# A change to a kernel

A Trainium2 kernel in raw Bass. Each change is traced through the code before it is run; then its result is given, and at the end why.

## The kernel

This version passes the check below. Parts that the changes do not touch are left out, as marked.

~~~python
import concourse.bass as bass
from concourse import mybir
from contextlib import ExitStack
P = 128
N = 256
NT = N // P
D = 1024
KC = D // P
HALF = 512
E = 8448
ET = E // P
NH = 64
OO_TILES = 5
BEFORE_OO = 48
HO = list(range(1 + OO_TILES, ET))
OO = list(range(1, 1 + OO_TILES))
LOT = 3
HH_LOT = 2
def lots():
    end = len(HO) - LOT
    parts = [HO[i:i + LOT] for i in range(0, BEFORE_OO, LOT)] + [OO[:LOT], OO[LOT:]]
    parts += [HO[i:i + LOT] for i in range(BEFORE_OO, end, LOT)] + [HO[end:end + 2], HO[end + 2:]]
    parts.insert(HH_LOT, [0])
    return parts
LOTS = lots()
NLOTS = len(LOTS)
EARLY = list(range(1 + OO_TILES))
ENTRY = [len(EARLY) + sum(map(len, LOTS[:g])) for g in range(NLOTS + 1)]
COUNTED = EARLY + [t for lot in LOTS for t in lot if t > OO_TILES]
NTH = {t: i for i, t in enumerate(COUNTED)}
LTH = {t: i for i, t in enumerate(t for lot in LOTS for t in lot)}
LAST_OO = [OO[-1] in lot for lot in LOTS].index(True)
GATHERED = [t for lot in LOTS for t in lot if t != 0]
PLACE = {t: i for i, t in enumerate(GATHERED)}
WSLOTS = 4
NP = 12
NQ = 8
RING = 9
WRING = 6
LRING = 6
SPLIT = 2 * KC
HH = 2 * KC
PLAIN = 3 * KC
JOBS = 4 * KC
CHUNKS = SPLIT + HH + PLAIN + 2 * KC
PACE = [2, 2, 2, 2] + [2, 2, 1, 2, 1] + [2, 2, 2, 2] + [2, 1, 1, 1, 1]
JOBS_IN = [0] * (HH_LOT + 1) + PACE + [0] * (NLOTS - HH_LOT - 1 - len(PACE))
FREED = len(GATHERED) - NP
HN_SLOT = [(FREED + k) % NP for k in range(KC)]
ROW_SLOT = (FREED + KC) % NP
BREP_SLOT = (FREED + KC + NT) % NP
BIASES = 5
LOW0 = 32
NEG = -3.0e38
EPS = 1e-5
TAIL = (1, 0)
FREED_Q = len(GATHERED) - NQ
assert FREED_Q % NQ + 3 <= NQ
assert ROW_SLOT + NT <= NP
def uses_before(q):
    gone = q - WSLOTS
    return gone + 1 if gone < SPLIT + HH + PLAIN else SPLIT + HH + PLAIN + (gone - SPLIT - HH - PLAIN) // 2 + 1
def gnn_block(nc, x, edge_ids, edge_w, weights, bias_rows, w_a, b_a, l1_bias, out):
    f32, f32r, bf16, i32 = mybir.dt.float32, mybir.dt.float32r, mybir.dt.bfloat16, mybir.dt.int32
    ALU = mybir.AluOpType
    ACT = mybir.ActivationFunctionType
    AX = mybir.AxisListType
    h_rows = nc.dram_tensor("h_rows", (N, D), f32, kind="Internal").ap()
    p_ho = nc.dram_tensor("p_ho", (N, D), f32, kind="Internal").ap()
    q_ho = nc.dram_tensor("q_ho", (N, D), f32, kind="Internal").ap()
    p_oo = nc.dram_tensor("p_oo", (N, D), f32, kind="Internal").ap()
    q_oo = nc.dram_tensor("q_oo", (N, D), f32, kind="Internal").ap()
    by_tile = lambda t: t.rearrange("(a p) d -> p a d", p=P)
    ctx = ExitStack()
    with ctx:
        sb = lambda name, shape, dt: ctx.enter_context(nc.sbuf_tensor(name, shape, dt))
        pb = lambda name, shape, dt: ctx.enter_context(nc.psum_tensor(name, shape, dt))
        sem = lambda name: ctx.enter_context(nc.semaphore(name))
        def shared(*makes):
            with ExitStack() as part:
                return [part.enter_context(nc.sbuf_tensor(*m)) for m in makes]
        _, hsT = shared(("t_low", [P, 2, NT, D], f32), ("hsT", [P, 2, KC, P], f32))
        x1, AT, Wd, h2, h2T = shared(("x1", [P, NT, D], f32), ("AT", [P, NT, N], f32), ("Wd", [P, NT, N], f32),
                                     ("h2", [P, NT, N], f32), ("h2T", [P, NT, N], f32))
        T = sb("T", [P, 3, NT, D], f32)
        W = sb("W", [P, WSLOTS, D], f32)
        hT = sb("hT", [P, KC, N], f32)
        Wh, Wl, hTh, hTl = shared(("Wh", [P, WSLOTS, D], f32r), ("Wl", [P, WSLOTS, D], f32r),
                                  ("hTh", [P, KC, N], f32r), ("hTl", [P, KC, N], f32r))
        _, inv, off, Z, Ex, z, zT = shared(("gq_low", [P, FREED_Q % NQ, D], f32), ("inv", [P, NT, N], f32),
                                           ("off", [P, NT, N], f32), ("Z", [P, NT, N], f32), ("Ex", [P, NT, N], f32),
                                           ("z", [P, HALF], f32), ("zT", [P, HALF], f32))
        Gq = sb("Gq", [P, NQ, D], f32)
        RW = sb("RW", [P, WRING, 2, N], f32r)
        RL = sb("RL", [P, LRING, 2, N], f32r)
        xs, h = shared(("xs", [P, NT, D], f32), ("h", [P, NT, D], f32))
        _, hs = shared(("gp_low", [P, NP - 2, D], f32), ("hs", [P, 2, D], f32))
        Gp = sb("Gp", [P, NP, D], f32)
        hn_w = [Gp[:, slot, :] for slot in HN_SLOT]
        rows_h = Gp[:, ROW_SLOT:ROW_SLOT + NT, :]
        brep = Gp[:, BREP_SLOT, :]
        wa = sb("wa", [P, D], f32)
        biases = sb("biases", [LOW0 + 32, D], f32r)
        selr = sb("selr", [LOW0 + 32, BIASES], f32r)
        ids = sb("ids", [P, ET, 2], i32)
        idf = sb("idf", [P, ET, 2], f32)
        ewh = sb("ewh", [P, ET], f32r)
        ewl = sb("ewl", [P, ET], f32r)
        sel = sb("sel", [LOW0 + 32, BIASES], f32)
        ident = sb("ident", [P, P], f32)
        iota = sb("iota", [P, N], f32)
        zero = sb("zero", [P, HALF], bf16)
        bar = sb("bar", [P, 1], f32)
        st = sb("st", [P, NT, 2, 6], f32)
        mv = sb("mv", [P, NT, 2], f32)
        sd = sb("sd", [P, NT], f32)
        rs = sb("rs", [P, NT], f32)
        nb = sb("nb", [P, NT], f32)
        epst = sb("epst", [P, 1], f32)
        minus = sb("minus", [P, 1], f32)
        unit = sb("unit", [P, 1], f32)
# ... lines 122 to 136 left out
        A = sb("A", [P, NT, N], f32)
        den = sb("den", [P, NT], f32)
        psG = pb("psG", [P, 4, HALF], f32)
        psB = pb("psB", [P, 2, HALF], f32)
        psA = pb("psA", [P, NT, N], f32)
        psW = pb("psW", [P, NT, N], f32)
        psC = psB[:, 0, :].rearrange("p (c n) -> p c n", n=N)
        psF = psB[:, 1, :].rearrange("p (c n) -> p c n", n=N)
        whole = lambda ps: ps[:, :, :].rearrange("p c n -> p (c n)")
        hT_banks = [psB[:, 0, :], psB[:, 1, :], whole(psA), whole(psW)]
        s_x = [sem(f"x_in{t}") for t in range(NT)]
        s_ids, s_ew, s_wa, s_small = map(sem, ("ids_in", "ew_in", "wa_in", "small_in"))
        s_w = [sem(f"w_in{i}") for i in range(WSLOTS)]
        s_hi, s_lo, s_wused = sem("w_high_made"), sem("w_low_made"), sem("w_used")
        s_lb, s_const, s_eps, s_pool = sem("l1_bias_in"), sem("const_made"), sem("eps_made"), sem("pool_step")
# ... lines 152 to 157 left out
        s_v = sem("vector_step")
# ... lines 159 to 169 left out
        s_alpha = sem("A_over_den")
        s_xlo, s_ylo = sem("x_again"), sem("tail_columns_ready")
        s_AT, s_ATc, s_up = sem("AT_made"), sem("AT_copied"), sem("update_made")
        s_Wd, s_st2, s_sd2, s_nb2, s_h2 = sem("Wd_copied"), sem("var2"), sem("std2"), sem("norm2"), sem("h2_made")
        s_h2T, s_h2Tc, s_y, s_o, s_out = sem("h2T_made"), sem("h2T_copied"), sem("y_made"), sem("out_ready"), sem("out_stored")
        s_var, s_sd, s_nb = sem("var1"), sem("std1"), sem("norm1")
        s_half, s_evd = sem("first_rows_ready"), sem("odd_banks_copied")
        s_cm, s_fewc = sem("counts_guarded"), sem("few_counted")
        s_hn, s_hr = sem("hn_weights_in"), sem("rows_again")
        s_z, s_zc, s_zT, s_zTc = sem("sums_made"), sem("sums_copied"), sem("sumsT_made"), sem("sumsT_copied")
        ALL_JOBS = SPLIT + HH + JOBS
        block = ctx.enter_context(nc.Block())
        @block.sync
        def _(sp):
            for t in range(NT):
                sp.dma_start(xs[:, t, :], by_tile(x)[:, t, :]).then_inc(s_x[t], 16)
            def load(q):
                sp.dma_start(W[:, q % WSLOTS, :], weights[q * P:(q + 1) * P, :]).then_inc(s_w[q % WSLOTS], 16)
            sp.dma_start(ids[:, :, :], edge_ids).then_inc(s_ids, 16)
            for q in range(WSLOTS):
                load(q)
            sp.dma_start(ew[:, :], edge_w).then_inc(s_ew, 16)
            sp.wait_ge(s_const, 1)
            for p0 in (0, LOW0):
                sp.dma_start(brow[p0:p0 + BIASES, :], bias_rows).then_inc(s_small, 16)
            sp.dma_start(bar[:, :], b_a.broadcast_to((P, 1))).then_inc(s_small, 16)
            for q in range(WSLOTS, CHUNKS):
                if q - WSLOTS < SPLIT:
                    sp.wait_ge(s_lo, q - WSLOTS + 1)
                else:
                    sp.wait_ge(s_wused, uses_before(q))
                load(q)
                if q == 2 * WSLOTS:
                    sp.dma_start(wa[:, :], w_a.broadcast_to((P, D))).then_inc(s_wa, 16)
            for k in range(KC):
                sp.wait_ge(s_used, FREED + k + 1)
                sp.dma_start(hn_w[k], weights[(CHUNKS + k) * P:(CHUNKS + k + 1) * P, :]).then_inc(s_hn, 16)
            sp.wait_ge(s_used, FREED + KC + NT)
            sp.wait_ge(s_hst, 16)
            sp.dma_start(rows_h, by_tile(h_rows)).then_inc(s_hr, 16)
            sp.wait_ge(s_used, FREED + KC + NT + 1)
            sp.dma_start(brep, l1_bias.broadcast_to((P, D))).then_inc(s_lb, 16)
            sp.wait_ge(s_tab[2], 16)
            sp.dma_start(x1[:, :, :], by_tile(x)).then_inc(s_xlo, 16)
            for n, t in enumerate(TAIL):
                sp.wait_ge(s_ylo, n + 1)
                sp.dma_start(by_tile(out)[:, t, N:D], x1[:, t, N:D]).then_inc(s_out, 16)
            for n, t in enumerate(TAIL):
                sp.wait_ge(s_o, n + 1)
                sp.dma_start(by_tile(out)[:, t, 0:N], x1[:, t, 0:N]).then_inc(s_out, 16)
            sp.wait_ge(s_out, 16 * 2 * NT)
        @block.gpsimd
        def _(pool):
            nc.gpsimd.memset(epst[:, :], EPS).then_inc(s_eps, 1)
            nc.gpsimd.memset(minus[:, :], -1.0)
            nc.gpsimd.memset(unit[:, :], 1.0)
            nc.gpsimd.memset(ident[:, :], 0.0).then_inc(s_pool, 1)
            nc.gpsimd.memset(sel[:, :], 0.0).then_inc(s_pool, 1)
            nc.gpsimd.memset(brow[:, :], 0.0).then_inc(s_pool, 1)
            nc.gpsimd.memset(zero[:, :], 0.0)
            nc.gpsimd.iota(iota[:, :], pattern=[[1, N]], base=0, channel_multiplier=0,
                           allow_small_or_imprecise_dtypes=True)
            pool.wait_ge(s_pool, 3)
            nc.gpsimd.affine_select(out=ident[:, :], in_=ident[:, :], compare_op=ALU.not_equal, fill=1.0, base=0,
                                    pattern=[[-1, P]], channel_multiplier=1)
            nc.gpsimd.affine_select(out=sel[:, :], in_=sel[:, :], compare_op=ALU.not_equal, fill=1.0, base=0,
                                    pattern=[[-1, BIASES]], channel_multiplier=1).then_inc(s_pool, 1)
            pool.wait_ge(s_pool, 4)
            nc.gpsimd.affine_select(out=sel[:, :], in_=sel[:, :], compare_op=ALU.not_equal, fill=1.0, base=-LOW0,
                                    pattern=[[-1, BIASES]], channel_multiplier=1).then_inc(s_const, 1)
            pool.wait_ge(s_ids, 16)
            nc.gpsimd.tensor_copy(idf[:, :, :], ids[:, :, :]).then_inc(s_idf, 1)
            pool.wait_ge(s_hst, 16)
            for c in range(2):
                nc.gpsimd.indirect_dma_start(out=hs[:, c, :], out_offset=None, in_=h_rows,
                                             in_offset=bass.IndirectOffsetOnAxis(ap=ids[:, 0, c:c + 1], axis=0)
                                             ).then_inc(s_hg[c], 16)
            def p_rows(i):
                if i >= NP:
                    pool.wait_ge(s_used, i - NP + 1)
                elif i == 0:
                    pool.wait_ge(s_tab[0], 32)
                    pool.wait_ge(s_hT, 4)
                elif i == NP - 2:
                    pool.wait_ge(s_hsT, 4)
                t = GATHERED[i]
                if t == 1:
                    pool.wait_ge(s_tab[2], 16)
                nc.gpsimd.indirect_dma_start(out=Gp[:, i % NP, :], out_offset=None, in_=p_oo if t <= OO_TILES else p_ho,
                                             in_offset=bass.IndirectOffsetOnAxis(ap=ids[:, t, 0:1], axis=0)
                                             ).then_inc(s_gp[i % NP], 16)
            def q_rows(i):
                if i >= NQ:
                    pool.wait_ge(s_sum, i - NQ + 1)
                elif i == 0:
                    pool.wait_ge(s_tab[1], 32)
                t = GATHERED[i]
                if t == 1:
                    pool.wait_ge(s_tab[3], 16)
                nc.gpsimd.indirect_dma_start(out=Gq[:, i % NQ, :], out_offset=None, in_=q_oo if t <= OO_TILES else q_ho,
                                             in_offset=bass.IndirectOffsetOnAxis(ap=ids[:, t, 1:2], axis=0)
                                             ).then_inc(s_gq[i % NQ], 16)
            for i in range(NP):
                p_rows(i)
            for i in range(NP):
                q_rows(i)
            for i in range(NP, len(GATHERED)):
                q_rows(i)
                p_rows(i)
        @block.scalar
        def _(act):
            act.wait_ge(s_eps, 1)
            nc.scalar.activation(warm[:, :], epst[:, :], ACT.Sqrt)
            for t in range(NT):
                act.wait_ge(s_var, t + 1)
                nc.scalar.activation(sd[:, t:t + 1], mv[:, t, 1:2], ACT.Sqrt, bias=epst[:, 0:1]).then_inc(s_sd, 1)
                act.wait_ge(s_nb, t + 1)
                nc.scalar.activation(h[:, t, :], xs[:, t, :], ACT.Relu, bias=nb[:, t:t + 1],
                                     scale=rs[:, t:t + 1]).then_inc(s_h, 1)
            act.wait_ge(s_h, NT)
            act.dma_start(by_tile(h_rows), h[:, :, :]).then_inc(s_hst, 16)
            def high(q):
                act.wait_ge(s_w[q % WSLOTS], 16 * (q // WSLOTS + 1))
                if q >= WSLOTS:
                    act.wait_ge(s_wused, q - WSLOTS + 1)
                nc.scalar.copy(Wh[:, q % WSLOTS, :], W[:, q % WSLOTS, :]).then_inc(s_hi, 1)
            def highs(q0, q1):
                for q in range(q0, q1):
                    high(q)
            def evac_even(unit):
                for t in range(NT):
                    if t == 0:
                        act.wait_ge(s_half, unit + 1)
                    else:
                        act.wait_ge(s_wused, (unit + 1) * KC)
                    nc.scalar.copy(T[:, unit, t, 0:HALF], psG[:, 2 * t, :]).then_inc(s_evac, 1)
                    act.wait_ge(s_evac, 2 * unit + t + 1)
                    act.wait_ge(s_evd, 2 * unit + t + 1)
                    act.dma_start(by_tile((p_ho, q_ho)[unit])[:, t, :], T[:, unit, t, :]).then_inc(s_tab[unit], 16)
            def evac(jobs, table):
                act.wait_ge(s_wused, jobs)
                for b in range(2 * NT):
                    nc.scalar.copy(T[:, table, b // 2, b % 2 * HALF:(b % 2 + 1) * HALF], psG[:, b, :]
                                   ).then_inc(s_evac, 1)
            def store(copied, table, dram, stored):
                act.wait_ge(s_evac, copied)
                act.dma_start(by_tile(dram), T[:, table, :, :]).then_inc(stored, 16)
            for b in range(4):
                highs(b, b + 1)
# ... lines 319 to 326 left out
            act.wait_ge(s_ew, 16)
            nc.scalar.copy(ewh[:, :], ew[:, :]).then_inc(s_ewh, 1)
            act.wait_ge(s_small, 48)
            nc.scalar.copy(biases[:, :], brow[:, :]).then_inc(s_bh, 1)
            act.wait_ge(s_const, 1)
            nc.scalar.copy(selr[:, :], sel[:, :]).then_inc(s_bh, 1)
            highs(6, KC + 3)
            evac_even(0)
            highs(KC + 3, KC + 4)
            for r in range(4):
                highs(KC + 4 + r, KC + 5 + r)
                act.wait_ge(s_hsT, r + 1)
                nc.scalar.copy(hsT[:, r // 2, 4 * (r % 2):4 * (r % 2) + 4, :],
                               psB[:, r % 2, :].rearrange("p (k e) -> p k e", e=P)).then_inc(s_hsTc, 1)
            evac_even(1)
            def weight_products(first, tiles):
                for i, t in enumerate(tiles):
                    w = NTH[t]
                    act.wait_ge(s_ohs, first + i + 1)
                    if w >= WRING:
                        act.wait_ge(s_counted, w - WRING + 1)
                    for half, val in enumerate((ewh, ewl)):
                        last = nc.scalar.activation(RW[:, w % WRING, half, :], ohs[:, (first + i) % RING, :].bitcast(f32),
                                                    ACT.Copy, scale=val[:, t:t + 1].bitcast(f32))
                    last.then_inc(s_wprod, 1)
            def logit_products(g):
                act.wait_ge(s_split, g + 1)
                for i, t in enumerate(LOTS[g]):
                    n = LTH[t]
                    if n >= LRING:
                        act.wait_ge(s_placed, n - LRING + 1)
                    for half, val in enumerate((lgh, lgl)):
                        last = nc.scalar.activation(RL[:, n % LRING, half, :],
                                                    ohs[:, (ENTRY[g] + i) % RING, :].bitcast(f32), ACT.Copy,
                                                    scale=val[:, g % 2, i:i + 1].bitcast(f32))
                    last.then_inc(s_lprod, 1)
            def guard_counts():
                act.wait_ge(s_counted, ET)
                act.wait_ge(s_sum, FREED_Q + 1)
                nc.scalar.activation(inv[:, :, :], psC, ACT.Relu, bias=minus[:, 0:1]).then_inc(s_cm, 1)
                nc.scalar.activation(off[:, :, :], psC, ACT.Relu, bias=unit[:, 0:1], scale=-1.0).then_inc(s_cm, 1)
                act.wait_ge(s_cm, 2)
                nc.scalar.mul(off[:, :, :], off[:, :, :], NEG).then_inc(s_cm, 1)
            def lot_weights(g):
                if LOTS[g][0] > OO_TILES:
                    weight_products(ENTRY[g], LOTS[g])
            for kind, bank in enumerate((psF, psC)):
                act.wait_ge(s_fewc, kind + 1)
                nc.scalar.copy(few[:, kind, :, :], bank).then_inc(s_few, 1)
            weight_products(0, EARLY)
            lot_weights(0)
            done = 0
            for g in range(NLOTS):
# ... lines 380 to 386 left out
                if g == HH_LOT or g == LAST_OO:
                    act.wait_ge(s_placed, LTH[LOTS[g][-1]] + 1)
                    nc.scalar.copy(L_few[:, g // LAST_OO, :, :], psF).then_inc(s_Lfew, 1)
                done += JOBS_IN[g]
                if g - LAST_OO == 1:
# ... lines 392 to 404 left out
            for c in range(NT):
                nc.scalar.activation(Ex[:, c, :], Z[:, c, :], ACT.Exp, bias=nm[:, 1, c:c + 1]).then_inc(s_ex, 1)
            act.wait_ge(s_ed, 2)
            nc.scalar.activation(fall[:, :], ed[:, :], ACT.Exp).then_inc(s_fall, 1)
            nc.scalar.activation(warm[:, :], epst[:, :], ACT.Sqrt)
            act.wait_ge(s_counted, ET)
            nc.scalar.copy(Wd[:, :, :], psW[:, :, :]).then_inc(s_Wd, 1)
            for j in range(NT):
                act.wait_ge(s_AT, j + 1)
                nc.scalar.copy(AT[:, j, :], psB[:, j, 0:N]).then_inc(s_ATc, 1)
            act.wait_ge(s_z, 1)
            nc.scalar.copy(z[:, :], whole(psW)).then_inc(s_zc, 1)
            act.wait_ge(s_zT, 1)
            nc.scalar.copy(zT[:, :], whole(psW)).then_inc(s_zTc, 1)
            for n, t in enumerate(TAIL):
                act.wait_ge(s_st2, n + 1)
                nc.scalar.activation(sd[:, t:t + 1], mv[:, t, 1:2], ACT.Sqrt, bias=epst[:, 0:1]).then_inc(s_sd2, 1)
                act.wait_ge(s_nb2, n + 1)
                nc.scalar.activation(h2[:, t, :], x1[:, t, 0:N], ACT.Relu, bias=nb[:, t:t + 1],
                                     scale=rs[:, t:t + 1]).then_inc(s_h2, 1)
                act.wait_ge(s_h2T, n + 1)
                nc.scalar.copy(h2T[:, :, t * P:(t + 1) * P], psB[:, t, 0:N].rearrange("p (j n) -> p j n", n=P)
                               ).then_inc(s_h2Tc, 1)
        @block.vector
        def _(dve):
            steps = [0]
            def mark(ins):
                steps[0] += 1
                ins.then_inc(s_v, 1)
                return steps[0]
            def chain(ins):
                dve.wait_ge(s_v, mark(ins))
            def half_stats(t, b):
                chain(nc.vector.bn_stats(st[:, t, b, :], xs[:, t, b * HALF:(b + 1) * HALF]))
            def variance(t):
                nc.vector.bn_aggr(mv[:, t, :], st[:, t, :, :].rearrange("p b s -> p (b s)")).then_inc(s_var, 1)
            def norm(t):
                dve.wait_ge(s_sd, t + 1)
                chain(nc.vector.reciprocal(rs[:, t:t + 1], sd[:, t:t + 1]))
                nc.vector.scalar_tensor_tensor(out=nb[:, t:t + 1], in0=mv[:, t, 0:1], scalar=-1.0, in1=rs[:, t:t + 1],
                                               op0=ALU.mult, op1=ALU.mult).then_inc(s_nb, 1)
# ... lines 446 to 455 left out
            def low(q):
                dve.wait_ge(s_hi, q + 1)
                nc.vector.tensor_tensor(Wl[:, q % WSLOTS, :], W[:, q % WSLOTS, :], Wh[:, q % WSLOTS, :].bitcast(f32),
                                        ALU.subtract).then_inc(s_lo, 1)
# ... lines 460 to 470 left out
            def evac_odd(unit):
                for t in range(NT):
                    if t == 0:
                        dve.wait_ge(s_half, unit + 1)
                    else:
                        dve.wait_ge(s_wused, (unit + 1) * KC)
                    nc.vector.tensor_copy(T[:, unit, t, HALF:D], psG[:, 2 * t + 1, :]).then_inc(s_evd, 1)
            for k in range(KC):
                if k == 3:
# ... lines 480 to 487 left out
            def onehot(n, tile):
                if RING <= n < RING + len(EARLY):
                    dve.wait_ge(s_counted, n + 1 - RING)
                elif n >= RING:
                    dve.wait_ge(s_placed, n + 1 - RING - len(EARLY))
                nc.vector.tensor_scalar(ohs[:, n % RING, :], iota[:, :], idf[:, tile, 0:1], None, ALU.is_equal
                                        ).then_inc(s_ohs, 1)
                nc.vector.tensor_scalar(ohd[:, n % RING, :], iota[:, :], idf[:, tile, 1:2], None, ALU.is_equal
                                        ).then_inc(s_ohd, 1)
            def total(i):
                dve.wait_ge(s_gp[i % NP], 16 * (i // NP + 1))
                dve.wait_ge(s_gq[i % NQ], 16 * (i // NQ + 1))
                nc.vector.tensor_tensor(Gp[:, i % NP, :], Gp[:, i % NP, :], Gq[:, i % NQ, :], ALU.add).then_inc(s_sum, 1)
            def logit(i, col):
                dve.wait_ge(s_sum, i + 1)
                nc.vector.scalar_tensor_tensor(out=Gp[:, i % NP, :], in0=Gp[:, i % NP, :], scalar=0.0, in1=wa[:, :],
                                               op0=ALU.max, op1=ALU.mult, accum_out=col).then_inc(s_used, 1)
            def hh_logit(col):
                dve.wait_ge(s_wused, SPLIT + HH)
                both = psG[:, 0:2, :].rearrange("p b d -> p (b d)")
                nc.vector.scalar_tensor_tensor(out=both, in0=both, scalar=0.0, in1=wa[:, :], op0=ALU.max, op1=ALU.mult,
                                               accum_out=col).then_inc(s_hh, 1)
            def lot_onehots(g, k0, k1):
                if g < NLOTS:
                    for k in range(k0, min(k1, len(LOTS[g]))):
                        onehot(ENTRY[g] + k, LOTS[g][k])
            def lot_start(g):
                if g < NLOTS and LOTS[g][0]:
                    total(PLACE[LOTS[g][0]])
# ... lines 517 to 541 left out
            def few_counts():
                dve.wait_ge(s_few, 2)
                chain(nc.vector.tensor_scalar(inv_few[:, :, :, :], few[:, :, :, :], 1.0, None, ALU.max))
                chain(nc.vector.reciprocal(inv_few[:, :, :, :], inv_few[:, :, :, :]))
                chain(nc.vector.tensor_scalar(off_few[:, :, :, :], few[:, :, :, :], 0.5, NEG, ALU.is_lt, ALU.mult))
            def few_max():
                dve.wait_ge(s_Lfew, 2)
                chain(nc.vector.tensor_tensor(L_few[:, :, :, :], L_few[:, :, :, :], inv_few[:, :, :, :], ALU.mult))
                chain(nc.vector.tensor_tensor(L_few[:, :, :, :], L_few[:, :, :, :], off_few[:, :, :, :], ALU.add))
                for c in range(NT):
                    last = mark(nc.vector.tensor_reduce(mx[:, 0, c:c + 1], L_few[:, :, c, :], AX.XY, ALU.max))
                dve.wait_ge(s_v, last)
                nc.vector.tensor_scalar(nm[:, 0, :], mx[:, 0, :], -1.0, None, ALU.mult).then_inc(s_ef, 1)
            def few_sums():
                dve.wait_ge(s_exf, NT)
                chain(nc.vector.tensor_tensor(L_few[:, :, :, :], L_few[:, :, :, :], few[:, :, :, :], ALU.mult))
                chain(nc.vector.tensor_tensor(A[:, :, :], L_few[:, 0, :, :], L_few[:, 1, :, :], ALU.add))
# ... lines 559 to 578 left out
            for c in range(NT):
                dve.wait_ge(s_v, scaled - NT + 1 + c)
                largest = mark(nc.vector.tensor_tensor_reduce(out=Z[:, c, :], in0=Z[:, c, :], in1=off[:, c, :], scale=1.0,
                                                              scalar=mx[:, 0, c:c + 1], op0=ALU.add, op1=ALU.max,
                                                              accum_out=mx[:, 1, c:c + 1]))
            dve.wait_ge(s_v, largest)
            nc.vector.tensor_scalar(nm[:, 1, :], mx[:, 1, :], -1.0, None, ALU.mult).then_inc(s_ed, 1)
            nc.vector.tensor_tensor(ed[:, :], mx[:, 0, :], mx[:, 1, :], ALU.subtract).then_inc(s_ed, 1)
# ... lines 587 to 590 left out
            for c in range(NT):
                dve.wait_ge(s_v, scaled - NT + 1 + c)
                summed = mark(nc.vector.scalar_tensor_tensor(out=A[:, c, :], in0=A[:, c, :], scalar=fall[:, c:c + 1],
                                                             in1=Ex[:, c, :], op0=ALU.mult, op1=ALU.add,
                                                             accum_out=den[:, c:c + 1]))
            dve.wait_ge(s_v, summed)
            chain(nc.vector.tensor_scalar(den[:, :], den[:, :], 0.5, None, ALU.max))
            chain(nc.vector.reciprocal(den[:, :], den[:, :]))
            for c in range(NT):
                nc.vector.tensor_scalar(A[:, c, :], A[:, c, :], den[:, c:c + 1], None, ALU.mult).then_inc(s_alpha, 1)
            dve.wait_ge(s_lb, 16)
            dve.wait_ge(s_xlo, 16)
            for n, t in enumerate(TAIL):
                for half in range(2):
                    cols = slice(half * HALF, (half + 1) * HALF)
                    dve.wait_ge(s_up, 2 * n + half + 1)
                    chain(nc.vector.scalar_tensor_tensor(out=x1[:, t, cols], in0=psG[:, 2 * t + half, :], scalar=0.0,
                                                         in1=x1[:, t, cols], op0=ALU.max, op1=ALU.add))
                    chain(nc.vector.bn_stats(st[:, t, half, :], x1[:, t, cols]))
                nc.vector.bn_aggr(mv[:, t, :], st[:, t, :, :].rearrange("p b s -> p (b s)")).then_inc(s_st2, 1)
                dve.wait_ge(s_sd2, n + 1)
                chain(nc.vector.reciprocal(rs[:, t:t + 1], sd[:, t:t + 1]))
                nc.vector.scalar_tensor_tensor(out=nb[:, t:t + 1], in0=mv[:, t, 0:1], scalar=-1.0,
                                               in1=rs[:, t:t + 1], op0=ALU.mult, op1=ALU.mult).then_inc(s_nb2, 1)
            for n, t in enumerate(TAIL):
                nc.vector.tensor_tensor(x1[:, t, N:D], x1[:, t, N:D], brep[:, N:D], ALU.add).then_inc(s_ylo, 1)
                dve.wait_ge(s_h2, n + 1)
                chain(nc.vector.tensor_tensor(x1[:, t, 0:N], x1[:, t, 0:N], brep[:, 0:N], ALU.add))
            for n, t in enumerate(TAIL):
                dve.wait_ge(s_y, n + 1)
                nc.vector.tensor_tensor(x1[:, t, 0:N], x1[:, t, 0:N], (psW, psA)[t][:, 0, :], ALU.add).then_inc(s_o, 1)
        @block.tensor
        def _(pe):
# ... lines 624 to 633 left out
            def clear(bank):
                nc.tensor.matmul(bank, zero[:, 0:P], zero[:, :], start=True, stop=False, skip_group_check=True)
            def free(bank, unit):
                if unit < 2:
                    pe.wait_ge(s_evd if bank % 2 else s_evac, 2 * unit + bank // 2 + 1)
                else:
                    pe.wait_ge(s_evac, 4 * unit - 4 + bank + 1)
            def split_chunk(q, k, opened):
                pe.wait_ge(s_lo, q + 1)
                s = q % WSLOTS
                for t in range(NT):
# ... lines 645 to 651 left out
                    if k == KC - 1 and t == 0:
                        ins.then_inc(s_half, 1)
                ins.then_inc(s_wused, 1)
            def bias(row, rows, bank, unit):
                for half in range(2):
                    free(bank + half, unit)
                    nc.tensor.matmul(psG[rows, bank + half, :],
                                     selr[:, row:row + 1].broadcast_to((LOW0 + 32, rows.stop - rows.start)),
                                     biases[:, half * HALF:(half + 1) * HALF], start=True, stop=False,
                                     skip_group_check=True)
# ... lines 662 to 687 left out
            def chunk_in(q):
                pe.wait_ge(s_w[q % WSLOTS], 16 * (q // WSLOTS + 1))
            def place(maps, bank, slot):
                for c in range(NT):
                    for m in maps:
                        ins = nc.tensor.matmul(bank[:, c, :], ohd[:, slot, c * P:(c + 1) * P], m,
                                               start=False, stop=False, skip_group_check=True)
                return ins
            def count(first, tiles):
                for i, t in enumerate(tiles):
# ... lines 698 to 705 left out
                    pe.wait_ge(s_wprod, w + 1)
                    place([RW[:, w % WRING, half, :] for half in range(2)], psW, slot).then_inc(s_counted, 1)
            def early_counts():
                clear(psB[:, 1, :])
                clear(psB[:, 0, :])
                pe.wait_ge(s_ohs, len(EARLY))
                pe.wait_ge(s_ohd, len(EARLY))
                for n, t in enumerate(EARLY):
                    last = place([ohs[:, n % RING, :]], psF if t == 0 else psC, n % RING)
                    if t in (0, OO[-1]):
                        last.then_inc(s_fewc, 1)
            def lot_count(g):
                if g < NLOTS and LOTS[g][0] > OO_TILES:
                    count(ENTRY[g], LOTS[g])
# ... lines 720 to 753 left out
            def job(j):
                u, k = divmod(j, KC)
                if u < 3:
# ... lines 757 to 766 left out
                    for t in range(NT):
                        for half in range(2):
                            if u > 1 and k == 0:
                                free(2 * t + half, 1 + u)
                            last = nc.tensor.matmul(psG[:, 2 * t + half, :], hT[:, k, t * P:(t + 1) * P],
                                                    W[:, s, half * HALF:(half + 1) * HALF],
                                                    start=u != 1 and k == 0, stop=k == KC - 1, skip_group_check=True)
                    last.then_inc(s_wused, 1)
                    return
                q = SPLIT + HH + PLAIN + 2 * k
                on, hn = q % WSLOTS, (q + 1) % WSLOTS
                if k == 0:
                    for t in range(NT):
                        bias(3, everyone, 2 * t, 4)
                    bias(2, slice(0, NH), 0, 4)
                chunk_in(q)
                for half in range(2):
                    nc.tensor.matmul(psG[:, 2 + half, :], hT[:, k, P:N], W[:, on, half * HALF:(half + 1) * HALF],
                                     start=False, stop=False, skip_group_check=True)
                chunk_in(q + 1)
                for half in range(2):
                    cols = slice(half * HALF, (half + 1) * HALF)
                    nc.tensor.matmul(psG[0:NH, half, :], hT[:, k, 0:NH], W[:, hn, cols],
                                     start=False, stop=False, skip_group_check=True)
                    last = nc.tensor.matmul(psG[NH:P, half, :], hT[:, k, NH:P], W[:, on, cols],
                                            start=False, stop=False, skip_group_check=True)
                last.then_inc(s_wused, 1)
            pe.wait_ge(s_hTf, 4)
            jobs = iter(range(JOBS))
            for g in range(1, NLOTS):
                for _ in range(JOBS_IN[g]):
# ... lines 798 to 805 left out
            for j in range(NT):
                for c in range(NT):
                    pe.wait_ge(s_alpha, c + 1)
                    last = nc.tensor.transpose(psB[:, j, c * P:(c + 1) * P], A[:, c, j * P:(j + 1) * P], ident[:, :])
                last.then_inc(s_AT, 1)
            pe.wait_ge(s_ATc, NT)
            pe.wait_ge(s_evac, 16)
            pe.wait_ge(s_Wd, 1)
            pe.wait_ge(s_hr, 16)
            for half in range(2):
                rows = slice(half * NH, (half + 1) * NH)
                for j in range(NT):
                    last = nc.tensor.matmul(whole(psW)[rows, :], AT[:, j, 0:NH], rows_h[:, j, half * HALF:(half + 1) * HALF],
                                            start=j == 0, stop=j == NT - 1, skip_group_check=True)
            last.then_inc(s_z, 1)
            for half in range(2):
                for j in range(NT):
                    last = nc.tensor.matmul(psG[:, 2 + half, :], AT[:, j, P:N], T[:, 2, j, half * HALF:(half + 1) * HALF],
                                            start=False, stop=j == NT - 1, skip_group_check=True)
                last.then_inc(s_up, 1)
            pe.wait_ge(s_zc, 1)
            for b in range(4):
                last = nc.tensor.transpose(whole(psW)[:, b * P:(b + 1) * P], z[:, b * P:(b + 1) * P], ident[:, :])
            last.then_inc(s_zT, 1)
            pe.wait_ge(s_zTc, 1)
            pe.wait_ge(s_hn, 16 * KC)
            for half in range(2):
                cols = slice(half * HALF, (half + 1) * HALF)
                for k in range(KC):
                    c = k % 4 * P + k // 4 * NH
                    last = nc.tensor.matmul(psG[0:NH, half, :], zT[:, c:c + NH], hn_w[k][:, cols],
                                            start=False, stop=k == KC - 1, skip_group_check=True)
                    if k < NT:
                        nc.tensor.matmul(psG[NH:P, half, :], AT[:, k, NH:P], T[:, 2, k, cols],
                                         start=False, stop=k == NT - 1, skip_group_check=True)
                last.then_inc(s_up, 1)
            for n, t in enumerate(TAIL):
                pe.wait_ge(s_h2, n + 1)
                for j in range(NT):
                    last = nc.tensor.transpose(psB[:, t, j * P:(j + 1) * P], h2[:, t, j * P:(j + 1) * P], ident[:, :])
                last.then_inc(s_h2T, 1)
                pe.wait_ge(s_h2Tc, n + 1)
                for j in range(NT):
                    last = nc.tensor.matmul((psW, psA)[t][:, 0, :], h2T[:, j, t * P:(t + 1) * P], Wd[:, j, :],
                                            start=j == 0, stop=j == NT - 1)
                last.then_inc(s_y, 1)
def kernel(**inputs):
    import numpy as np
    import concourse.bacc as bacc
    from concourse.bass_utils import run_bass_kernel_spmd
    a = {k: np.asarray(v) for k, v in inputs.items()}
    D_ = 1024
    top = lambda w: a[f"L0_gnn_W_{w}"][:D_]
    bot = lambda w: a[f"L0_gnn_W_{w}"][D_:]
    cols = lambda v: v.reshape(-1, 128).T
    both = np.stack([top("on").reshape(-1, 128, D_), top("hn").reshape(-1, 128, D_)], axis=1).reshape(-1, D_)
    arrays = {
        "x": a["x"],
        "edge_ids": np.ascontiguousarray(np.stack([cols(a["src"]), cols(a["dst"])], axis=2)),
        "edge_w": np.ascontiguousarray(cols(a["edge_weight"])),
        "weights": np.ascontiguousarray(np.concatenate(
            [top("ho"), bot("ho"), top("hh"), bot("hh"), top("oo"), bot("oo"), bot("on"), both, bot("hn")])),
        "bias_rows": np.ascontiguousarray(np.stack([a[f"L0_gnn_b_{w}"] for w in ("ho", "hh", "hn", "on", "oo")])),
        "w_a": np.ascontiguousarray(a["L0_gnn_W_a"].reshape(1, -1)),
        "b_a": a["L0_gnn_b_a"].reshape(1, 1),
        "l1_bias": a["L1_gnn_bias"].reshape(1, -1),
    }
    nc = bacc.Bacc("TRN2", target_bir_lowering=False, num_devices=1)
    aps = [nc.dram_tensor(k, v.shape, mybir.dt.from_np(v.dtype), kind="ExternalInput").ap() for k, v in arrays.items()]
    out = nc.dram_tensor("out", a["x"].shape, mybir.dt.float32, kind="ExternalOutput").ap()
    gnn_block(nc, *aps, out)
    return run_bass_kernel_spmd(nc, [arrays], core_ids=[0]).results[0]["out"]
~~~

## The check

Each version is built for the chip and then run in the instruction-level simulator with its race detector on. The run must end, and the outputs must be finite and agree with the reference within bounds. A version can fail by a data race, a semaphore race, a deadlock, NaN or inf, wrong values, a read of memory that it has not written, or a refusal by the build. The simulator fills memory that was never written with NaN and refuses most reads of bytes that still belong to an earlier tile.

## Change 1, to the kernel above

~~~diff
--- before.py
+++ after.py
@@ -87,9 +87,9 @@
         hT = sb("hT", [P, KC, N], f32)
         Wh, Wl, hTh, hTl = shared(("Wh", [P, WSLOTS, D], f32r), ("Wl", [P, WSLOTS, D], f32r),
                                   ("hTh", [P, KC, N], f32r), ("hTl", [P, KC, N], f32r))
-        _, inv, off, Z, Ex, z, zT = shared(("gq_low", [P, FREED_Q % NQ, D], f32), ("inv", [P, NT, N], f32),
+        _, inv, off, Z, Ex, zT = shared(("gq_low", [P, FREED_Q % NQ, D], f32), ("inv", [P, NT, N], f32),
                                            ("off", [P, NT, N], f32), ("Z", [P, NT, N], f32), ("Ex", [P, NT, N], f32),
-                                           ("z", [P, HALF], f32), ("zT", [P, HALF], f32))
+                                           ("zT", [P, KC, NH], f32))
         Gq = sb("Gq", [P, NQ, D], f32)
         RW = sb("RW", [P, WRING, 2, N], f32r)
         RL = sb("RL", [P, LRING, 2, N], f32r)
@@ -106,6 +106,7 @@
         idf = sb("idf", [P, ET, 2], f32)
         ewh = sb("ewh", [P, ET], f32r)
         ewl = sb("ewl", [P, ET], f32r)
+        selk = sb("selk", [LOW0 + 32, 3 * NH], f32r)
         sel = sb("sel", [LOW0 + 32, BIASES], f32)
         ident = sb("ident", [P, P], f32)
         iota = sb("iota", [P, N], f32)
@@ -140,8 +141,10 @@
         psB = pb("psB", [P, 2, HALF], f32)
         psA = pb("psA", [P, NT, N], f32)
         psW = pb("psW", [P, NT, N], f32)
+        lower, upper = slice(0, NH), slice(NH, P)
         psC = psB[:, 0, :].rearrange("p (c n) -> p c n", n=N)
         psF = psB[:, 1, :].rearrange("p (c n) -> p c n", n=N)
+        psS = psB[:, 0, N:N + 2 * 6]
         whole = lambda ps: ps[:, :, :].rearrange("p c n -> p (c n)")
         hT_banks = [psB[:, 0, :], psB[:, 1, :], whole(psA), whole(psW)]
         s_x = [sem(f"x_in{t}") for t in range(NT)]
@@ -176,7 +179,8 @@
         s_half, s_evd = sem("first_rows_ready"), sem("odd_banks_copied")
         s_cm, s_fewc = sem("counts_guarded"), sem("few_counted")
         s_hn, s_hr = sem("hn_weights_in"), sem("rows_again")
-        s_z, s_zc, s_zT, s_zTc = sem("sums_made"), sem("sums_copied"), sem("sumsT_made"), sem("sumsT_copied")
+        s_selk = sem("kinds_of_rows")
+        s_zT, s_zTc, s_stp, s_sts = sem("sumsT_made"), sem("sumsT_copied"), sem("piece_stats"), sem("stats_moved")
         ALL_JOBS = SPLIT + HH + JOBS
         block = ctx.enter_context(nc.Block())
         @block.sync
@@ -210,14 +214,20 @@
             sp.wait_ge(s_used, FREED + KC + NT + 1)
             sp.dma_start(brep, l1_bias.broadcast_to((P, D))).then_inc(s_lb, 16)
             sp.wait_ge(s_tab[2], 16)
-            sp.dma_start(x1[:, :, :], by_tile(x)).then_inc(s_xlo, 16)
-            for n, t in enumerate(TAIL):
-                sp.wait_ge(s_ylo, n + 1)
-                sp.dma_start(by_tile(out)[:, t, N:D], x1[:, t, N:D]).then_inc(s_out, 16)
+            sp.dma_start(x1[:, 1, :], x[P:N, :]).then_inc(s_xlo, 16)
+            sp.dma_start(x1[:, 0, 0:HALF], x[0:P, 0:HALF]).then_inc(s_xlo, 16)
+            for rows, place_of in ((lower, upper), (upper, lower)):
+                sp.dma_start(x1[place_of, 0, HALF:D], x[rows, HALF:D]).then_inc(s_xlo, 16)
+            sp.wait_ge(s_ylo, 1)
+            sp.dma_start(out[P:N, N:D], x1[:, 1, N:D]).then_inc(s_out, 16)
+            sp.wait_ge(s_ylo, 2)
+            sp.dma_start(out[0:P, N:HALF], x1[:, 0, N:HALF]).then_inc(s_out, 16)
+            for rows, place_of in ((lower, upper), (upper, lower)):
+                sp.dma_start(out[rows, HALF:D], x1[place_of, 0, HALF:D]).then_inc(s_out, 16)
             for n, t in enumerate(TAIL):
                 sp.wait_ge(s_o, n + 1)
                 sp.dma_start(by_tile(out)[:, t, 0:N], x1[:, t, 0:N]).then_inc(s_out, 16)
-            sp.wait_ge(s_out, 16 * 2 * NT)
+            sp.wait_ge(s_out, 16 * (2 * NT + 2))
         @block.gpsimd
         def _(pool):
             nc.gpsimd.memset(epst[:, :], EPS).then_inc(s_eps, 1)
@@ -339,6 +349,9 @@
                 nc.scalar.copy(hsT[:, r // 2, 4 * (r % 2):4 * (r % 2) + 4, :],
                                psB[:, r % 2, :].rearrange("p (k e) -> p k e", e=P)).then_inc(s_hsTc, 1)
             evac_even(1)
+            for n, row in enumerate((2, 3, 2)):
+                nc.scalar.copy(selk[:, n * NH:(n + 1) * NH], sel[:, row:row + 1].broadcast_to((LOW0 + 32, NH))
+                               ).then_inc(s_selk, 1)
             def weight_products(first, tiles):
                 for i, t in enumerate(tiles):
                     w = NTH[t]
@@ -412,10 +425,8 @@
             for j in range(NT):
                 act.wait_ge(s_AT, j + 1)
                 nc.scalar.copy(AT[:, j, :], psB[:, j, 0:N]).then_inc(s_ATc, 1)
-            act.wait_ge(s_z, 1)
-            nc.scalar.copy(z[:, :], whole(psW)).then_inc(s_zc, 1)
             act.wait_ge(s_zT, 1)
-            nc.scalar.copy(zT[:, :], whole(psW)).then_inc(s_zTc, 1)
+            nc.scalar.copy(zT[:, :, :], whole(psW).rearrange("p (k n) -> p k n", n=NH)).then_inc(s_zTc, 1)
             for n, t in enumerate(TAIL):
                 act.wait_ge(s_st2, n + 1)
                 nc.scalar.activation(sd[:, t:t + 1], mv[:, t, 1:2], ACT.Sqrt, bias=epst[:, 0:1]).then_inc(s_sd2, 1)
@@ -599,15 +610,20 @@
             for c in range(NT):
                 nc.vector.tensor_scalar(A[:, c, :], A[:, c, :], den[:, c:c + 1], None, ALU.mult).then_inc(s_alpha, 1)
             dve.wait_ge(s_lb, 16)
-            dve.wait_ge(s_xlo, 16)
+            dve.wait_ge(s_xlo, 16 * 4)
             for n, t in enumerate(TAIL):
                 for half in range(2):
                     cols = slice(half * HALF, (half + 1) * HALF)
                     dve.wait_ge(s_up, 2 * n + half + 1)
                     chain(nc.vector.scalar_tensor_tensor(out=x1[:, t, cols], in0=psG[:, 2 * t + half, :], scalar=0.0,
                                                          in1=x1[:, t, cols], op0=ALU.max, op1=ALU.add))
-                    chain(nc.vector.bn_stats(st[:, t, half, :], x1[:, t, cols]))
-                nc.vector.bn_aggr(mv[:, t, :], st[:, t, :, :].rearrange("p b s -> p (b s)")).then_inc(s_st2, 1)
+                    nc.vector.bn_stats(st[:, t, half, :], x1[:, t, cols]).then_inc(s_stp, 1)
+                if t:
+                    dve.wait_ge(s_stp, 2)
+                    nc.vector.bn_aggr(mv[:, t, :], st[:, t, :, :].rearrange("p b s -> p (b s)")).then_inc(s_st2, 1)
+                else:
+                    dve.wait_ge(s_sts, 1)
+                    nc.vector.bn_aggr(mv[:, t, :], psS).then_inc(s_st2, 1)
                 dve.wait_ge(s_sd2, n + 1)
                 chain(nc.vector.reciprocal(rs[:, t:t + 1], sd[:, t:t + 1]))
                 nc.vector.scalar_tensor_tensor(out=nb[:, t:t + 1], in0=mv[:, t, 0:1], scalar=-1.0,
@@ -776,9 +792,13 @@
                 q = SPLIT + HH + PLAIN + 2 * k
                 on, hn = q % WSLOTS, (q + 1) % WSLOTS
                 if k == 0:
-                    for t in range(NT):
-                        bias(3, everyone, 2 * t, 4)
-                    bias(2, slice(0, NH), 0, 4)
+                    bias(3, everyone, 2, 4)
+                    pe.wait_ge(s_selk, 3)
+                    for half in range(2):
+                        free(half, 4)
+                        nc.tensor.matmul(psG[:, half, :], selk[:, half * NH:half * NH + P],
+                                         biases[:, half * HALF:(half + 1) * HALF], start=True, stop=False,
+                                         skip_group_check=True)
                 chunk_in(q)
                 for half in range(2):
                     nc.tensor.matmul(psG[:, 2 + half, :], hT[:, k, P:N], W[:, on, half * HALF:(half + 1) * HALF],
@@ -786,9 +806,9 @@
                 chunk_in(q + 1)
                 for half in range(2):
                     cols = slice(half * HALF, (half + 1) * HALF)
-                    nc.tensor.matmul(psG[0:NH, half, :], hT[:, k, 0:NH], W[:, hn, cols],
+                    nc.tensor.matmul(psG[(lower, upper)[half], half, :], hT[:, k, 0:NH], W[:, hn, cols],
                                      start=False, stop=False, skip_group_check=True)
-                    last = nc.tensor.matmul(psG[NH:P, half, :], hT[:, k, NH:P], W[:, on, cols],
+                    last = nc.tensor.matmul(psG[(upper, lower)[half], half, :], hT[:, k, NH:P], W[:, on, cols],
                                             start=False, stop=False, skip_group_check=True)
                 last.then_inc(s_wused, 1)
             pe.wait_ge(s_hTf, 4)
@@ -812,43 +832,59 @@
             pe.wait_ge(s_evac, 16)
             pe.wait_ge(s_Wd, 1)
             pe.wait_ge(s_hr, 16)
-            for half in range(2):
-                rows = slice(half * NH, (half + 1) * NH)
+            for k in range(KC):
                 for j in range(NT):
-                    last = nc.tensor.matmul(whole(psW)[rows, :], AT[:, j, 0:NH], rows_h[:, j, half * HALF:(half + 1) * HALF],
-                                            start=j == 0, stop=j == NT - 1, skip_group_check=True)
-            last.then_inc(s_z, 1)
+                    last = nc.tensor.matmul(whole(psW)[:, k * NH:(k + 1) * NH], rows_h[:, j, k * P:(k + 1) * P],
+                                            AT[:, j, 0:NH], start=j == 0, stop=j == NT - 1, skip_group_check=True)
+            last.then_inc(s_zT, 1)
             for half in range(2):
                 for j in range(NT):
                     last = nc.tensor.matmul(psG[:, 2 + half, :], AT[:, j, P:N], T[:, 2, j, half * HALF:(half + 1) * HALF],
                                             start=False, stop=j == NT - 1, skip_group_check=True)
                 last.then_inc(s_up, 1)
-            pe.wait_ge(s_zc, 1)
-            for b in range(4):
-                last = nc.tensor.transpose(whole(psW)[:, b * P:(b + 1) * P], z[:, b * P:(b + 1) * P], ident[:, :])
-            last.then_inc(s_zT, 1)
             pe.wait_ge(s_zTc, 1)
             pe.wait_ge(s_hn, 16 * KC)
-            for half in range(2):
-                cols = slice(half * HALF, (half + 1) * HALF)
-                for k in range(KC):
-                    c = k % 4 * P + k // 4 * NH
-                    last = nc.tensor.matmul(psG[0:NH, half, :], zT[:, c:c + NH], hn_w[k][:, cols],
-                                            start=False, stop=k == KC - 1, skip_group_check=True)
-                    if k < NT:
-                        nc.tensor.matmul(psG[NH:P, half, :], AT[:, k, NH:P], T[:, 2, k, cols],
-                                         start=False, stop=k == NT - 1, skip_group_check=True)
-                last.then_inc(s_up, 1)
-            for n, t in enumerate(TAIL):
+            def h2_turned(n, t):
                 pe.wait_ge(s_h2, n + 1)
                 for j in range(NT):
-                    last = nc.tensor.transpose(psB[:, t, j * P:(j + 1) * P], h2[:, t, j * P:(j + 1) * P], ident[:, :])
-                last.then_inc(s_h2T, 1)
+                    ins = nc.tensor.transpose(psB[:, t, j * P:(j + 1) * P], h2[:, t, j * P:(j + 1) * P], ident[:, :])
+                ins.then_inc(s_h2T, 1)
+            def second_layer(n, t):
                 pe.wait_ge(s_h2Tc, n + 1)
                 for j in range(NT):
-                    last = nc.tensor.matmul((psW, psA)[t][:, 0, :], h2T[:, j, t * P:(t + 1) * P], Wd[:, j, :],
-                                            start=j == 0, stop=j == NT - 1)
-                last.then_inc(s_y, 1)
+                    ins = nc.tensor.matmul((psW, psA)[t][:, 0, :], h2T[:, j, t * P:(t + 1) * P], Wd[:, j, :],
+                                           start=j == 0, stop=j == NT - 1)
+                ins.then_inc(s_y, 1)
+            def hn_rows(half, k):
+                return nc.tensor.matmul(psG[(lower, upper)[half], half, :], zT[:, k, :],
+                                        hn_w[k][:, half * HALF:(half + 1) * HALF],
+                                        start=False, stop=k == KC - 1, skip_group_check=True)
+            def on_rows(half, j):
+                return nc.tensor.matmul(psG[(upper, lower)[half], half, :], AT[:, j, NH:P],
+                                        T[:, 2, j, half * HALF:(half + 1) * HALF],
+                                        start=False, stop=j == NT - 1, skip_group_check=True)
+            for i in range(KC + NT):
+                if i < KC:
+                    last = hn_rows(0, i)
+                else:
+                    on_rows(1, i - KC)
+                if i == KC - 1:
+                    last.then_inc(s_up, 1)
+                last = on_rows(0, i) if i < NT else hn_rows(1, i - NT)
+                if i == KC - 2:
+                    h2_turned(0, 1)
+            last.then_inc(s_up, 1)
+            def swapped_stats():
+                pe.wait_ge(s_stp, 4)
+                nc.tensor.matmul(psS[:, 0:6], ident[:, :], st[:, 0, 0, :], start=True, stop=True, skip_group_check=True)
+                nc.tensor.matmul(psS[lower, 6:12], ident[:, upper], st[:, 0, 1, :], start=True, stop=True,
+                                 skip_group_check=True)
+                nc.tensor.matmul(psS[upper, 6:12], ident[:, lower], st[:, 0, 1, :], start=True, stop=True,
+                                 skip_group_check=True).then_inc(s_sts, 1)
+            second_layer(0, 1)
+            swapped_stats()
+            h2_turned(1, 0)
+            second_layer(1, 0)
 def kernel(**inputs):
     import numpy as np
     import concourse.bacc as bacc
~~~

### Trace

1. Hunks in order.
- a. `z` dropped; `zT` becomes [P, KC, NH], the same 2 KiB, now sixth in the group sharing `Gq`.
- b. New `selk` (f32r, [64, 192]); `lower`, `upper`; `psS = psB[:, 0, 256:268]`.
- c. Semaphores: `s_z`, `s_zc` go; `s_selk`, `s_stp`, `s_sts` come.
- d. SP: `x1` loaded in four DMAs, with tile 0's columns 512:1024 partition-swapped; stores swapped back; final `s_out` 96.
- e. ACT: three copies into `selk`; the `z` copy removed; `zT` copied from `psW`.
- f. DVE: `s_xlo` 64; `bn_stats` signals `s_stp`; tile 0 aggregates from `psS`.
- g. PE `job`: bias of banks 0, 1 through `selk`; bank 1 rows swapped.
- h. PE tail: `zT` made directly in `psW`; `hn_rows`/`on_rows` interleaved; `swapped_stats`; reordered second layer.

2. Space and aliasing. `selk` adds 768 bytes per partition; the total cannot be formed, since lines 122 to 136 are left out. Does `zT` land on live `Gq` bytes? len(GATHERED) = 65, FREED_Q = 57, 57 % 8 = 1. `gq_low` takes 4 KiB; `inv`, `off`, `Z`, `Ex` take 4 to 12 KiB; `zT` moves from 14–16 KiB to 12–14 KiB, slot 3, where `z` lay. Slot 3 last holds i = 59. The copy waits on `s_zT`, which follows `s_alpha`, issued by DVE after every `total`. The slot is dead by then.

3. `selk`. ACT reads `sel` after its earlier `act.wait_ge(s_const, 1)`. Columns are rows (2, 3, 2). Half 0 uses columns 0:128: lower gets `hn`, upper `on`. Half 1 uses 64:192: lower `on`, upper `hn`. That matches `psG[(lower, upper)[half], half, :]` for `hn`. PE waits `s_selk` 3, all three increments. Both operands are f32r on 64 partitions. `free(0, 4)` and `free(1, 4)` wait `s_evac` 13 and 14 as before.

4. DMA counts. Four loads give `s_xlo` 64, waited in full. Stores: 1 + 1 + 2 + 2 = 6 DMAs, 96 = 16·(2·2+2). `s_ylo` 2 follows the add of `brep[:, N:D]`, equal on all partitions, so the swap does no harm. `x1[upper, 0, HALF:D]` holds rows 0:64 on load and store alike.

5. `zT` in `psW`. For k = 0: columns 0:64, j = 0 `start=True`, j = 1 adds. For k = 1 the start clears the bank's bits, but group 0 is finished; the Trainium skill, PSUM — Partial Sum Buffer, says the clear removes bits, not data. k = 7 ends at column 512. Shapes: lhsT [128, 128], rhs [128, 64]. `s_Wd` still precedes the writes, and `second_layer(1, 0)` rewrites `psW` after `s_zTc`. This closes.

6. The loop `for i in range(KC + NT)`, by hand.
- i = 0: `hn_rows(0, 0)`, `on_rows(0, 0)`. i = 1: `hn_rows(0, 1)`, `on_rows(0, 1)`; bank 0 upper is complete.
- i = 2 to 6: `hn_rows(0, i)`, `hn_rows(1, i − 2)`; at i = 6 `h2_turned(0, 1)`.
- i = 7: `hn_rows(0, 7)` raises `s_up` to 3, then `hn_rows(1, 5)`.
- i = 8, 9: `on_rows(1, 0)`, `hn_rows(1, 6)`, `on_rows(1, 1)`, `hn_rows(1, 7)`, which raises `s_up` to 4.
Does DVE read bank 0 at `s_up` 3 while PE writes it? After that point PE writes bank 1 only. The Trainium skill, TensorE: Matmul & The Clock Gate, says matmuls finish in program order, so 3 covers all bank 0 writes. Paired matmuls share a row tile and write different banks or quadrants. No conflict here.

7. Cycle at i = 6? `h2_turned(0, 1)` waits `s_h2` 1, which needs `s_nb2` 1, `s_sd2` 1, `s_st2` 1, `s_stp` 2 and `s_up` 2. PE gave `s_up` 2 before the loop. ACT reaches it after the `zT` copy, which PE already awaited. It proceeds. The write to `psB[:, 1, 0:256]` follows `s_ATc` 2.

8. Rest of the tail. ACT n = 0 copies `h2T` at `s_h2T` 1, and `second_layer(0, 1)` takes `s_h2Tc` 1. `swapped_stats` waits `s_stp` 4, needing `s_up` 4, given. DVE waits `s_sts` 1, aggregates, raises `s_st2` to 2; then `s_sd2` 2, `s_nb2` 2, `s_h2` 2, and `h2_turned(1, 0)` runs. No cycle. `s_stp` and `s_sts` each have one incrementing engine.

9. Removed chain after `bn_stats`. Who orders later accesses? `bn_aggr` for t = 1 waits `s_stp` 2. The later write of `x1[:, 1, N:D]` follows that wait. For t = 0, DVE waits `s_sts`, behind PE's `s_stp` 4, so the writes to `x1[:, 0, ...]` come after both reads. PE reads `st[:, 0]` after `s_stp` 4. Each `bn_stats` still follows the chained write of its columns.

10. `psS`, bank 0 of `psB`, columns 256:268. Earlier readers include the ACT copy of `AT` (`s_ATc` 2, waited) and `psC`, whose columns 256:512 are read in `guard_counts`, earlier on ACT than that copy; any further `psC` readers lie in left-out lines. ACT's n = 0 copy reads bank 1. The three matmuls write columns 0:6 on all partitions, then 6:12 on lower and upper: all 12 × 128 are written, each with `start=True`, none accumulating. `ident[:, upper]` as lhsT gives out[m] = st[64 + m], the stats of row m's second half, since that half sits on partition 64 + m. Correct; upper likewise. DVE's read is behind `s_sts`, on the last matmul. PE's next write to this bank, `h2_turned(1, 0)`, waits `s_h2` 2, which follows `s_st2` 2 from that `bn_aggr`. One PSUM input, fp32, and the PSUM table allows VectorE reads; whether `bn_aggr` has a rule of its own, the Trainium skill does not say.

11. Values. `mv[:, 0]` is unswapped, and only `x1[:, 0, 0:N]` is normalised, also unswapped. The stats pass through an fp32 identity matmul; how exactly, the Trainium skill does not say, but counts are small and the rest feeds a mean and a variance. `hn_rows` contracts `zT[:, k, :]`, features 128k onward, with `hn_w[k]`, as before. In `job`, bits of both banks are set by the full-partition bias matmul; lines 757 to 766 of `job` are left out.

12. Weighing. No step leads to a failure. Open points are the 768 bytes, `bn_aggr` from PSUM, and the rounding of the stats. The riskiest new access is DVE's read of `psS` beside PE's writes into that bank, closed by `dve.wait_ge(s_sts, 1)` before and `pe.wait_ge(s_h2, n + 1)` after. The forecast is a pass, with a build refusal the likeliest alternative.

Verdict before the run: it passes the check (chance of passing: 74 in 100).

### Result

The version passed the check. It also gave the right result on a Trainium2 chip.

## Why change 1 passed

A near version failed with a data race:

~~~text
PsumBankConflict: PSUM bank conflict (core 0): DVE READ(psG) and the earlier PE WRITE(psG) both use PSUM bank 0, partitions 0-31, and nothing orders them: the earlier instruction is PE instruction #1130 and engine DVE is only synchronized with PE instructions through #1127.
Prior Instruction I-3777 :  PE Matmult out=[dt.float32@psG_set+256:[[2048, 64], [1, 256]]] in=[dt.float32@Gp_set+256:[[12288, 128], [1, 256]], dt.float32@zT_set+448:[[512, 128], [1, 64]]] start_tensor_calc=False stop_tensor_calc=True tile_size=(128, 64) tile_position=(0, 0) 
[cut]
~~~

From that version to this one (the hunks that bear on the fault; 4 others are left out):

~~~diff
--- before.py
+++ after.py
@@ -616,31 +612,18 @@
             dve.wait_ge(s_lb, 16)
             dve.wait_ge(s_xlo, 16 * 4)
-            def node_rows(n, t):
+            for n, t in enumerate(TAIL):
+                for half in range(2):
+                    cols = slice(half * HALF, (half + 1) * HALF)
+                    dve.wait_ge(s_up, 2 * n + half + 1)
+                    chain(nc.vector.scalar_tensor_tensor(out=x1[:, t, cols], in0=psG[:, 2 * t + half, :], scalar=0.0,
+                                                         in1=x1[:, t, cols], op0=ALU.max, op1=ALU.add))
+                    nc.vector.bn_stats(st[:, t, half, :], x1[:, t, cols]).then_inc(s_stp, 1)
                 if t:
-                    for half in range(2):
-                        cols = slice(half * HALF, (half + 1) * HALF)
-                        dve.wait_ge(s_up, half + 1)
-                        chain(nc.vector.scalar_tensor_tensor(out=x1[:, t, cols], in0=psG[:, 2 * t + half, :], scalar=0.0,
-                                                             in1=x1[:, t, cols], op0=ALU.max, op1=ALU.add))
-                        chain(nc.vector.bn_stats(st[:, t, half, :], x1[:, t, cols]))
-                    stats = st[:, t, :, :].rearrange("p b s -> p (b s)")
+                    dve.wait_ge(s_stp, 2)
+                    nc.vector.bn_aggr(mv[:, t, :], st[:, t, :, :].rearrange("p b s -> p (b s)")).then_inc(s_st2, 1)
                 else:
-                    for p in range(PIECES):
-                        dve.wait_ge(s_up, 2 + p + 1)
-                        for half in range(2):
-                            cols = slice(half * HALF + p * PIECE, half * HALF + (p + 1) * PIECE)
-                            added = mark(nc.vector.scalar_tensor_tensor(
-                                out=x1[:, t, cols], in0=psG[:, half, p * PIECE:(p + 1) * PIECE], scalar=0.0,
-                                in1=x1[:, t, cols], op0=ALU.max, op1=ALU.add))
-                        for half in range(2):
-                            cols = slice(half * HALF + p * PIECE, half * HALF + (p + 1) * PIECE)
-                            dve.wait_ge(s_v, added - 1 + half)
-                            nc.vector.bn_stats(st2[:, half, p, :], x1[:, t, cols]).then_inc(s_stp, 1)
                     dve.wait_ge(s_sts, 1)
-                    stats = psS
-                nc.vector.bn_aggr(mv[:, t, :], stats).then_inc(s_st2, 1)
+                    nc.vector.bn_aggr(mv[:, t, :], psS).then_inc(s_st2, 1)
                 dve.wait_ge(s_sd2, n + 1)
-            for n, t in enumerate(TAIL):
-                node_rows(n, t)
                 chain(nc.vector.reciprocal(rs[:, t:t + 1], sd[:, t:t + 1]))
                 nc.vector.scalar_tensor_tensor(out=nb[:, t:t + 1], in0=mv[:, t, 0:1], scalar=-1.0,
@@ -876,27 +856,29 @@
                                            start=j == 0, stop=j == NT - 1)
                 ins.then_inc(s_y, 1)
-            def hn_rows(k, c0, c1):
-                for half in range(2):
-                    ins = nc.tensor.matmul(psG[(lower, upper)[half], half, c0:c1], zT[:, k, :],
-                                           hn_w[k][:, half * HALF + c0:half * HALF + c1],
-                                           start=False, stop=k == KC - 1, skip_group_check=True)
-                return ins
-            pe.wait_ge(s_zTc, 1)
-            pe.wait_ge(s_hn, 16 * KC)
-            for k in range(PIECED):
-                hn_rows(k, 0, HALF)
-            h2_turned(0, 1)
-            for p in range(PIECES):
-                for k in range(PIECED, KC):
-                    last = hn_rows(k, p * PIECE, (p + 1) * PIECE)
-                last.then_inc(s_up, 1)
+            def hn_rows(half, k):
+                return nc.tensor.matmul(psG[(lower, upper)[half], half, :], zT[:, k, :],
+                                        hn_w[k][:, half * HALF:(half + 1) * HALF],
+                                        start=False, stop=k == KC - 1, skip_group_check=True)
+            def on_rows(half, j):
+                return nc.tensor.matmul(psG[(upper, lower)[half], half, :], AT[:, j, NH:P],
+                                        T[:, 2, j, half * HALF:(half + 1) * HALF],
+                                        start=False, stop=j == NT - 1, skip_group_check=True)
+            for i in range(KC + NT):
+                if i < KC:
+                    last = hn_rows(0, i)
+                else:
+                    on_rows(1, i - KC)
+                if i == KC - 1:
+                    last.then_inc(s_up, 1)
+                last = on_rows(0, i) if i < NT else hn_rows(1, i - NT)
+                if i == KC - 2:
+                    h2_turned(0, 1)
+            last.then_inc(s_up, 1)
             def swapped_stats():
-                pe.wait_ge(s_stp, 2 * PIECES)
-                own, far = (st2[:, half, :, :].rearrange("p b s -> p (b s)") for half in range(2))
-                width = PIECES * 6
-                nc.tensor.matmul(psS[:, 0:width], ident[:, :], own, start=True, stop=True, skip_group_check=True)
-                nc.tensor.matmul(psS[lower, width:2 * width], ident[:, upper], far, start=True, stop=True,
+                pe.wait_ge(s_stp, 4)
+                nc.tensor.matmul(psS[:, 0:6], ident[:, :], st[:, 0, 0, :], start=True, stop=True, skip_group_check=True)
+                nc.tensor.matmul(psS[lower, 6:12], ident[:, upper], st[:, 0, 1, :], start=True, stop=True,
                                  skip_group_check=True)
-                nc.tensor.matmul(psS[upper, width:2 * width], ident[:, lower], far, start=True, stop=True,
+                nc.tensor.matmul(psS[upper, 6:12], ident[:, lower], st[:, 0, 1, :], start=True, stop=True,
                                  skip_group_check=True).then_inc(s_sts, 1)
             second_layer(0, 1)
~~~

The weakest place is the hand-over of `psG` banks 0 and 1 from PE to DVE through `s_up`. The deciding rule comes from the Trainium skill, PSUM — Partial Sum Buffer: two engines in one bank and quadrant collide even at disjoint columns, so the guard goes by bank.

Here `if i == KC - 1: last.then_inc(s_up, 1)` sits on `hn_rows(0, 7)`, the last write to bank 0, since `on_rows(0, i)` ended at i = 1. That raises `s_up` to 3. The five matmuls after it write bank 1, and the last raises `s_up` to 4. DVE's `dve.wait_ge(s_up, 2 * n + half + 1)` therefore opens each bank only once it is finished.

The near version cut by columns. It raised `s_up` to 3 after piece p = 0 (columns 0:256 of both banks), and DVE read `psG[:, half, p * PIECE:(p + 1) * PIECE]` while piece p = 1 still wrote columns 256:512 of the same banks. The message fits: I-3777 writes `psG_set+256`, 256 columns on 64 partitions, from `zT_set+448` (k = 7, 7·64). So #1130 is p = 1, k = 7, half 0, issued after #1127, the last PE instruction that DVE is synchronized with. The values of `PIECE` and `PIECED` are not printed; the width 256 is read from the message. The message does not print the DVE instruction. The p = 1 reads wait for `s_up` 4, which is raised after #1130, so the unordered read of bank 0 is the p = 0, half 0 read.

The trace in hindsight. The forecast was right. Step 6 decided it: it placed `s_up` 3 on `hn_rows(0, 7)` and found only bank 1 written afterwards, the very point where the near version broke. One clause of step 10 is false: not all further `psC` readers lie in left-out lines, since the printed `nc.scalar.copy(few[:, kind, :, :], bank)` reads `psC` too. It comes earlier on ACT than the `AT` copy, so the step's conclusion stands. Step 2's space total, any unprinted `psC` readers in step 10 and step 11's `job` rested on left-out lines, as each said; step 10's placing of `guard_counts` did too, since its call is not printed. The build accepted the 768 bytes of `selk` and `bn_aggr` reading `psS`. The right result on the chip shows that the identity matmul keeps the stats within bounds for these inputs.

To carry over. When PE hands a PSUM accumulation to another engine in parts, check that each increment sits on the last matmul into that bank and quadrant or on a later one. Disjoint columns of one bank do not separate the reader from later writes.
